# A change to a kernel

A Trainium2 kernel in raw Bass. Each change is traced through the code before it is run; then its result is given, and at the end why.

## The inputs

From the reference program:

~~~python
kernel_name = 'mk_perceiver_d1_seqx_r4_1ae3d5'
~~~

The reference program's inputs, by name, type and shape:

~~~text
x: float32 [2, 64, 256]
ctx_1024: float32 [2, 1024, 256]
L0_xattn_Wq: float32 [256, 1024]
L0_xattn_Wkv: float32 [256, 2048]
L0_xattn_null_key: float32 [64]
L0_xattn_null_value: float32 [64]
L0_xattn_Wout: float32 [1024, 256]
L0_xattn_bout: float32 [256]
L0_attn_Wq: float32 [256, 256]
L0_attn_Wk: float32 [256, 256]
L0_attn_Wv: float32 [256, 512]
L0_attn_Wg: float32 [256, 512]
L0_attn_Wgk1: float32 [256, 16]
L0_attn_Wgk2: float32 [16, 256]
L0_attn_bgk2: float32 [256]
L0_attn_Wo: float32 [512, 256]
L0_attn_g_norm_weight: float32 [128]
L0_ffn_wg: float32 [256, 8]
L0_ffn_fc1_w: float32 [8, 1024, 256]
L0_ffn_fc1_b: float32 [8, 1024]
L0_ffn_fc2_w: float32 [8, 1024, 256]
L0_ffn_fc2_b: float32 [8, 256]
L0_ffn_ln_gamma: float32 [256]
L0_ffn_ln_beta: float32 [256]
~~~

## The kernel

This version passes the check below. Parts that the changes do not touch are left out, as marked.

~~~python
from contextlib import ExitStack
import numpy as np
import concourse.bass as bass
from concourse import mybir
F32 = mybir.dt.float32
F32R = mybir.dt.float32r
BF16 = mybir.dt.bfloat16
F16 = mybir.dt.float16
U32 = mybir.dt.uint32
ALU = mybir.AluOpType
ACT = mybir.ActivationFunctionType
AX = mybir.AxisListType
P = 128
B, S, D = 2, 64, 256
NK = 1024
H, DH = 16, 64
INNER = H * DH
DC = D // P
CK = 256
NC = NK // CK
KT = CK // P
G = 2
HG = H // G
PG = HG // 2
NPAIR = H // 2
PK = PG // KT
LH, LDK, LDV, LR = 4, 64, 128, 16
UNIT = 1024.0
SCORE_SCALE = DH ** -0.5 / UNIT ** 2
LEVELS = [32, 16, 8, 4, 2, 1]
NL = len(LEVELS)
GATE_NORM = 16.0
E, FH = 8, 1024
FC = FH // P
N_TOK = B * S
EX = E + 4
CAP = 2 * int(1.25 * ((N_TOK + E - 1) // E))
SLOTS = 64
LN_EPS = 1e-5
GATE_EPS = 1.1920929e-07
assert B * S == P and CAP <= SLOTS
C_EYE, C_ONES, C_STRICT, C_IOTA8, C_FIRST, C_MASK, C_DECAY, C_SLOT = 0, 128, 256, 384, 392, 400, 784, 1552
C_WIDTH = C_SLOT + E * SLOTS
def shape_constants():
# ... lines 45 to 51 left out
    for n, half in enumerate(LEVELS):
        block, right = t // (2 * half), t // half % 2 == 1
        edge = block * 2 * half + half
        cols = t[right]
        same = block[:, None] == block[None, cols]
        c[:, C_MASK + n * 64:C_MASK + (n + 1) * 64] = same & ~right[:, None]
        u, at = t[:, None], t[None, :]
        in_right = (u >= edge[None, :]) & (u <= at)
        in_left = (u > at) & (u < edge[None, :])
        c[:, C_DECAY + n * P:C_DECAY + (n + 1) * P] = np.where(right[None, :], in_right, in_left)
    c[:, C_SLOT:] = np.arange(1, E * SLOTS + 1)
    return c
def block_kernel(nc, a, out):
    with ExitStack() as whole:
        def sem(name):
            return whole.enter_context(nc.semaphore(name))
        def alloc(stack, name, shape, dt=F32):
            return stack.enter_context(nc.sbuf_tensor(name, shape, dt))
        ps = whole.enter_context(nc.psum_tensor("ps", [P, 8, 512], F32))
        def keep(name, shape, dt=F32):
            return alloc(whole, name, shape, dt)
        const = keep("const", [P, C_WIDTH])
        eye = const[:, C_EYE:C_EYE + P]
        strict = const[:, C_STRICT:C_STRICT + P]
        ones = const[:, C_ONES:C_ONES + P]
        iota8 = const[:, C_IOTA8:C_IOTA8 + E]
        first_slot = const[:, C_FIRST:C_FIRST + E]
        slot_no = const[:, C_SLOT:C_SLOT + E * SLOTS]
        minus_half = keep("minus_half", [P, LH])
        eps = keep("eps", [P, 2])
        warmer = keep("warmer", [P, 512], BF16)
        strict_b = keep("strict_b", [P, P], BF16)
        ones_b = keep("ones_b", [P, P], BF16)
        x0 = keep("x0", [P, D])
        x1 = keep("x1", [P, D + EX])
        x2 = keep("x2", [P, D])
        xn = keep("xn", [P, D])
        xnT = keep("xnT", [P, DC, P])
        bout = keep("bout", [P, D])
        gamma = keep("gamma", [P, D])
        beta = keep("beta", [P, D])
        gnorm = keep("gnorm", [P, LDV])
        stat = keep("stat", [P, 4, 16])
        w_lq = keep("w_lq", [P, DC, LH * LDK])
        w_lk = keep("w_lk", [P, DC, LH * LDK])
        w_lv = keep("w_lv", [P, DC, LH * LDV])
        w_lg = keep("w_lg", [P, DC, LH * LDV])
        w_lo = keep("w_lo", [P, LH, D + EX])
        w_loT = keep("w_loT", [P, DC, LH * LDV])
        w_rc = keep("w_rc", [P, DC, EX])
        route = keep("route", [P, EX])
        w_gk2 = keep("w_gk2", [32, LH * LDK])
        w_gkT = xn[0:LR]
        gk_bias = x2
        gk_mean = keep("gk_mean", [32, 2])
# ... lines 107 to 110 left out
        w_k_stage = alloc(attn_a, "w_k_stage", [P, G * KT, DC, PK * P])
        stage_t = alloc(attn_a, "stage_t", [P, 2, DC, CK])
        stage_n = alloc(attn_a, "stage_n", [P, 2, KT, D])
        w_k_h = alloc(attn_a, "w_k_h", [P, G * KT, DC, PK * P], F32R)
        w_k_l = alloc(attn_a, "w_k_l", [P, G * KT, DC, PK * P], F32R)
# ... lines 116 to 120 left out
        NE = 4
# ... lines 122 to 142 left out
        for e in range(E):
            w1.append(keep(f"w1_{e}", [P, DC, FH]))
            w2.append(keep(f"w2_{e}", [P, FC, D]))
        lin = ExitStack()
        qk = alloc(lin, "qk", [P, 2, 2 * (P + LEVELS[0])])
        gate = alloc(lin, "gate", [P, 4, LH * LDK])
        lv = alloc(lin, "lv", [P, LH * LDV])
        silu = alloc(lin, "silu", [P, LH * LDV])
        gate_h = alloc(lin, "gate_h", [P, 2, P], F32R)
        gate_l = alloc(lin, "gate_l", [P, 2, P], F32R)
        spans = alloc(lin, "spans", [P, NL * P], F32R)
        loT = alloc(lin, "loT", [P, 4, P])
        sides = alloc(lin, "sides", [P, 2, NL, P])
        fused_room = sides[:].rearrange("p j l t -> p (j l t)")
        w_fused = fused_room[:, 0:DC * D].rearrange("p (c n) -> p c n", c=DC)
        x1T = alloc(lin, "x1T", [P, DC, P])
        att = alloc(lin, "att", [P, LH, P])
        lo = sides[:].rearrange("p j n t -> p (j n t)").rearrange("p (k d) -> p k d", d=LH * LDV)
        lstat = alloc(lin, "lstat", [P, 4, LH])
        lin.close()
        moe = whole
        top = alloc(moe, "top", [P, E])
        top_idx = alloc(moe, "top_idx", [P, E], U32)
        below = alloc(moe, "below", [P, E])
        top_exp = alloc(moe, "top_exp", [P, E])
        gate_sum = alloc(moe, "gate_sum", [P, 4])
        gates = alloc(moe, "gates", [P, 2])
        pick = alloc(moe, "pick", [P, 2, E], BF16)
        kept = alloc(moe, "kept", [P, 2, E])
        place = alloc(moe, "place", [P, 2, E])
        picked = alloc(moe, "picked", [P, 2, E])
        slot = alloc(moe, "slot", [P, 2])
        fin = alloc(moe, "fin", [P, 2, D])
        xc = fin[:, 0]
        xn_h = alloc(moe, "xn_h", [P, D], F32R)
        xn_l = alloc(moe, "xn_l", [P, D], F32R)
        onehot = alloc(moe, "onehot", [P, E * SLOTS], F32R)
        gated = alloc(moe, "gated", [P, 2, E * SLOTS])
        gatedT = alloc(moe, "gatedT", [P, E // 2, P])
        xd = alloc(moe, "xd", [P, DC, E * SLOTS])
        hid = alloc(moe, "hid", [P, FH])
        hu = alloc(moe, "hu", [P, FC, 2, CAP])
        ht = alloc(moe, "ht", [P, FC, 2, CAP])
        hT = alloc(moe, "hT", [P, 2, FC, 2, SLOTS])
        ysb = alloc(moe, "ysb", [P, 2, D])
        ld_x = sem("ld_x")
        ld_eye = sem("ld_eye")
        ld_const = sem("ld_const")
        half_ready = sem("half_ready")
        eps_ready = sem("eps_ready")
        aggr_ready = sem("aggr_ready")
        warmer_ready = sem("warmer_ready")
        ld_wq = [sem(f"ld_wq{half}") for half in range(2)]
        ld_wk = [sem(f"ld_wk{i}") for i in range(G * KT)]
        ld_ctx = [sem(f"ld_ctx{n}") for n in range(B * NC)]
        ld_ctxT = [sem(f"ld_ctxT{n}") for n in range(B * NC)]
        ld_null = sem("ld_null")
        ld_null_v = sem("ld_null_v")
        ld_wv = sem("ld_wv")
        ld_lin = sem("ld_lin")
        ld_small = sem("ld_small")
        ld_exp = [sem(f"ld_exp{e}") for e in range(E)]
        st_out = sem("st_out")
        dve_seq = sem("dve_seq")
        act_seq = sem("act_seq")
        var_ready = sem("var_ready")
        rstd_ready = sem("rstd_ready")
        xn_ready = sem("xn_ready")
# ... lines 211 to 236 left out
        el_ready = sem("el_ready")
        esum_ready = sem("esum_ready")
        mix_done = sem("mix_done")
        mixT_ready = sem("mixT_ready")
        mixT_last = sem("mixT_last")
        den_psum = sem("den_psum")
        share_ready = sem("share_ready")
        o_psum = sem("o_psum")
        o_ready = sem("o_ready")
        wo_psum = sem("wo_psum")
        x0_ready = sem("x0_ready")
        x1_ready = sem("x1_ready")
        gk_centred = sem("gk_centred")
        fused_psum = sem("fused_psum")
        fused_ready = sem("fused_ready")
        x1T_psum = sem("x1T_psum")
        x1T_ready = sem("x1T_ready")
        logit_ready = sem("logit_ready")
        lq_psum = sem("lq_psum")
        lq_ready = sem("lq_ready")
        spans_ready = sem("spans_ready")
        sides_ready = sem("sides_ready")
        hT_zero = sem("hT_zero")
        logit_psum = sem("logit_psum")
        qk_psum = sem("qk_psum")
# ... lines 262 to 311 left out
        out_ready = sem("out_ready")
        units = [(b, c, g) for b in range(B) for c in range(NC) for g in range(G)]
        NU = len(units)
        STEPS = NU * KT
        AHEAD = KT + 1
        def mix_bank(half, g):
            return 2 * half + g
        K_BANK, S_BANK = 4, 6
        NULL_BANK = 5
        Q_BANK = (1, 0, 2, 3)
        SPREAD_BANK = (6, 7, 1, 0)
        Y_BANK = (2, 5)
        def den_bank(g):
            return (4, 6)[g]
        def value_bank(g):
            return (5, 7)[g]
        def w_k_piece(w, i):
            return w[:, i]
        block = whole.enter_context(nc.Block())
        @block.sync
        def _(sp):
            def load_ctxT(n):
                if n >= 2:
                    if n == 2:
                        sp.wait_ge(first_ready, 1)
                    else:
                        sp.wait_ge(ctxT_ready, n - 2)
                sp.dma_start(stage_t[:, n % 2], a["ctxT"][n]).then_inc(ld_ctxT[n], 16)
            def load_ctx(n):
                if n >= 2:
                    sp.wait_ge(ctx_ready, n - 1)
                sp.dma_start(stage_n[:, n % 2], a["ctx"][n]).then_inc(ld_ctx[n], 16)
            def chunked(name, p=P):
                return a[name].rearrange("(c p) n -> p c n", p=p)
            def in_each_row(name):
                return a[name].rearrange("(o d) -> o d", o=1).broadcast_to([P, a[name].shape[0]])
            sp.dma_start(x0[:], a["x"]).then_inc(ld_x, 16)
            def load_wk(i):
                sp.dma_start(w_k_piece(w_k_stage, i), a["Wk"][i]).then_inc(ld_wk[i], 16)
            sp.dma_start(w_q[:, 0], a["Wq"][0]).then_inc(ld_wq[0], 16)
            load_wk(0)
            load_ctxT(0)
            sp.wait_ge(ld_x, 16)
            sp.dma_start(w_q[:, 1], a["Wq"][1]).then_inc(ld_wq[1], 16)
# ... lines 356 to 358 left out
            load_wk(2)
            sp.wait_ge(ld_ctxT[0], 16)
            load_wk(3)
            sp.wait_ge(ld_wq[1], 16)
# ... lines 363 to 389 left out
            sp.dma_start(w_lg[:], chunked("lWg")).then_inc(ld_lin, 16)
            sp.dma_start(w_lo[:, :, 0:D], chunked("lWo")).then_inc(ld_lin, 16)
            sp.dma_start(w_loT[:], chunked("lWoT")).then_inc(ld_lin, 16)
            sp.wait_ge(xnT_psum, 1)
# ... lines 394 to 396 left out
            sp.dma_start(w_route[:], chunked("wg")).then_inc(ld_lin, 16)
            for n in range(4, B * NC):
                load_ctx(n)
                if n + 1 < B * NC:
                    load_ctxT(n + 1)
            for e in range(E):
                if e == 0:
                    sp.wait_ge(ctx_ready, B * NC)
                    sp.wait_ge(ctxT_ready, B * NC - 1)
                if e == 1:
                    sp.wait_ge(k_psum, STEPS)
# ... lines 408 to 410 left out
                if e == 7:
                    sp.wait_ge(wo_psum, 1)
                sp.dma_start(w1[e][:], a["fc1T"][e].rearrange("(c p) n -> p c n", p=P)).then_inc(ld_exp[e], 16)
                sp.dma_start(w2[e][:], a["fc2"][e].rearrange("(c p) n -> p c n", p=P)).then_inc(ld_exp[e], 16)
            sp.wait_ge(out_ready, 1)
            sp.dma_start(out, fin[:, 1, :]).then_inc(st_out, 16)
            sp.wait_ge(st_out, 16)
        @block.gpsimd
        def _(pool):
            nc.gpsimd.memset(warmer[:], 0.5).then_inc(warmer_ready, 1)
            nc.gpsimd.memset(minus_half[:], -0.5).then_inc(half_ready, 1)
            nc.gpsimd.memset(eps[:, 0:1], LN_EPS).then_inc(eps_ready, 1)
            nc.gpsimd.memset(x1[:, D:D + EX], 0.0).then_inc(x1_ready, 1)
            nc.gpsimd.memset(eps[:, 1:2], 4.0 * LN_EPS).then_inc(eps_ready, 1)
            pool.wait_ge(half_ready, 1)
            def low_part(dst, full, high):
                return nc.gpsimd.tensor_tensor(dst, full, high.bitcast(F32), ALU.subtract)
            def split_wk(i):
                pool.wait_ge(ld_wk[i], 16)
                nc.gpsimd.tensor_copy(w_k_piece(w_k_h, i), w_k_piece(w_k_stage, i)).then_inc(wk_high[i], 1)
                pool.wait_ge(wk_high[i], 1)
                low_part(w_k_piece(w_k_l, i), w_k_piece(w_k_stage, i), w_k_piece(w_k_h, i)).then_inc(wk_ready[i], 1)
            def high_ctxT(n):
                pool.wait_ge(ld_ctxT[n], 16)
                if n >= 2:
                    pool.wait_ge(k_psum, G * KT * (n - 1))
                nc.gpsimd.tensor_copy(ctxT_h[:, n % 2], stage_t[:, n % 2]).then_inc(ctxT_high, 1)
            def high_ctx(n):
                pool.wait_ge(ld_ctx[n], 16)
                if n >= 2:
                    pool.wait_ge(mix_done, G * KT * (n - 1))
                nc.gpsimd.tensor_copy(ctx_h[:, n % 2], stage_n[:, n % 2]).then_inc(ctx_high, 1)
            def low_ctxT(n):
                pool.wait_ge(ctxT_high, n)
                low_part(ctxT_l[:, n % 2], stage_t[:, n % 2], ctxT_h[:, n % 2]).then_inc(ctxT_ready, 1)
            def low_ctx(n):
                pool.wait_ge(ctx_high, n + 1)
                low_part(ctx_l[:, n % 2], stage_n[:, n % 2], ctx_h[:, n % 2]).then_inc(ctx_ready, 1)
            for n in range(3):
                if n == 0:
                    pool.wait_ge(var_ready, 1)
                    nc.gpsimd.tensor_tensor(stat[:, 0, 9:10], stat[:, 0, 8:9], minus_half[:, 0:1],
                                            ALU.pow).then_inc(rstd_ready, 1)
                    split_wk(1)
# ... lines 455 to 457 left out
                    low_ctxT(1)
                    high_ctx(0)
                    low_ctx(0)
                    for n in range(1, B * NC):
                        if n + 1 < B * NC:
                            high_ctxT(n + 1)
                            low_ctxT(n + 1)
                        high_ctx(n)
                        low_ctx(n)
                    pool.wait_ge(ld_const, 16)
                    nc.gpsimd.tensor_copy(strict_b[:], strict).then_inc(triangle_ready, 1)
                    nc.gpsimd.tensor_copy(ones_b[:], ones).then_inc(triangle_ready, 1)
                    pool.wait_ge(wo_psum, 1)
                    nc.gpsimd.memset(w_rc[:, :, E:EX], -1.0 / D).then_inc(w_rc_ready, 1)
                    nc.gpsimd.tensor_copy(spans[:], const[:, C_DECAY:C_DECAY + NL * P]).then_inc(spans_ready, 1)
                if n == 2:
                    pool.wait_ge(rstd_ready, 3)
                    nc.gpsimd.memset(hT[:].rearrange("p n c e s -> p (n c e) s")[:, :, CAP:SLOTS], 0.0).then_inc(hT_zero, 1)
        @block.scalar
        def _(act):
            seq = [0]
            def link(ins):
                seq[0] += 1
                ins.then_inc(act_seq, 1)
                act.wait_ge(act_seq, seq[0])
            def copy(dst, src, done):
                nc.scalar.activation(dst, src, ACT.Copy).then_inc(done, 1)
            def deviation(n, made):
                act.wait_ge(aggr_ready, made)
                act.wait_ge(eps_ready, 2)
                link(nc.scalar.activation(stat[:, n, 8:9], stat[:, n, 7:8], ACT.Ln, bias=eps[:, 0:1]))
                nc.scalar.activation(stat[:, n, 9:10], stat[:, n, 8:9], ACT.Exp, scale=-0.5).then_inc(rstd_ready, 1)
            def split_wk(i):
                act.wait_ge(ld_wk[i], 16)
                copy(w_k_piece(w_k_h, i), w_k_piece(w_k_stage, i), wk_high[i])
            def query_tanh(m):
                act.wait_ge(q_psum, m + 1)
                src = ps[:, Q_BANK[m], 0:CK].rearrange("p (h d) -> p h d", d=DH)
                nc.scalar.activation(queries[:, 4 * m:4 * m + 4], src.unsqueeze(2).broadcast_to([P, 4, 2, DH]), ACT.Tanh,
                                     scale=stat[:, 0, 9:10]).then_inc(q_tanh, 1)
            def high_queries(m):
                act.wait_ge(qT_psum, m + 1)
                g, j = m // 2, 2 * (m % 2)
                nc.scalar.activation(q_two[:, g, :, 0, j:j + 2, :].rearrange("p r j t -> p r (j t)"),
                                     ps[:, SPREAD_BANK[m]].rearrange("p (r n) -> p r n", r=2), ACT.Copy,
                                     scale=UNIT).then_inc(q_high, 1)
            def keys_tanh(kp):
# ... lines 505 to 511 left out
                for r in range(2):
                    rows = slice(64 * r, 64 * r + 64)
                    nc.scalar.activation(keys[rows, u % 2, PK * i:PK * (i + 1), r],
                                         full[rows].rearrange("p (j n) -> p j n", j=PK), ACT.Copy,
                                         scale=UNIT).then_inc(k_high, 1)
            nc.scalar.dma_start(eye, a["eye"]).then_inc(ld_eye, 16)
            split_wk(0)
            act.wait_ge(rstd_ready, 1)
# ... lines 520 to 528 left out
            def exponentials(s):
                act.wait_ge(s_psum, s + 1)
                r = s % NE
                if s >= NE:
                    act.wait_ge(mix_done, s - NE + 1)
                full = ps[:, S_BANK + s % 2]
                nc.scalar.activation(ex_h[:, r], full, ACT.Exp, scale=SCORE_SCALE)
                nc.scalar.activation(full, full, ACT.Exp, scale=SCORE_SCALE).then_inc(e_ready, 1)
# ... lines 537 to 569 left out
            def decay_exp(bank):
                nc.scalar.activation(ps[:, bank], ps[:, bank], ACT.Exp, scale=1.0 / GATE_NORM).then_inc(dec_ready, 1)
# ... lines 572 to 607 left out
            act.wait_ge(rstd_ready, 3)
            nc.scalar.activation(xn[:], xc, ACT.Copy, scale=stat[:, 2, 9:10]).then_inc(xn_ready, 1)
            nc.scalar.activation(xn_h[:], xc, ACT.Copy, scale=stat[:, 2, 9:10]).then_inc(xnh_ready, 1)
            for c in range(DC):
                act.wait_ge(xd_psum, c + 1)
# ... lines 613 to 638 left out
        def _(dve):
            V = nc.vector
            seq = [0]
            def link(ins):
                seq[0] += 1
                ins.then_inc(dve_seq, 1)
                dve.wait_ge(dve_seq, seq[0])
            def norm_stats(n, src):
                link(V.bn_stats(stat[:, n, 0:6], src))
                if n:
                    V.bn_aggr(stat[:, n, 6:8], stat[:, n, 0:6]).then_inc(aggr_ready, 1)
                    return
                link(V.bn_aggr(stat[:, n, 6:8], stat[:, n, 0:6]))
                V.tensor_scalar(stat[:, n, 8:9], stat[:, n, 7:8], LN_EPS, None, ALU.add).then_inc(var_ready, 1)
            def normalise(n, dst, src):
                dve.wait_ge(rstd_ready, n + 1)
                return V.tensor_scalar(dst, src, stat[:, n, 6:7], stat[:, n, 9:10], ALU.subtract, ALU.mult)
            def low_part(dst, full, high):
                return V.tensor_tensor(dst, full, high.bitcast(F32), ALU.subtract)
            def split_wk(i):
                dve.wait_ge(wk_high[i], 1)
                low_part(w_k_piece(w_k_l, i), w_k_piece(w_k_stage, i), w_k_piece(w_k_h, i)).then_inc(wk_ready[i], 1)
            def low_queries(m):
                dve.wait_ge(q_high, m + 1)
                g, j = m // 2, 2 * (m % 2)
                high, low = [q_two[:, g, :, part, j:j + 2, :].rearrange("p r j t -> p r (j t)") for part in range(2)]
                V.scalar_tensor_tensor(out=low, in0=ps[:, SPREAD_BANK[m]].rearrange("p (r n) -> p r n", r=2),
                                       scalar=UNIT, in1=high, op0=ALU.mult, op1=ALU.subtract).then_inc(q_ready, 1)
            def low_keys(kp):
                u, i = divmod(kp, KT)
                for r in range(2):
                    mine, other = slice(64 * r, 64 * r + 64), slice(64 - 64 * r, 128 - 64 * r)
                    dve.wait_ge(k_high, 2 * kp + r + 1)
                    V.scalar_tensor_tensor(out=keys[other, u % 2, PK * i:PK * (i + 1), r],
                                           in0=ps[mine, K_BANK + kp % 2].rearrange("p (j n) -> p j n", j=PK), scalar=UNIT,
                                           in1=keys[mine, u % 2, PK * i:PK * (i + 1), r], op0=ALU.mult,
                                           op1=ALU.subtract).then_inc(k_ready, 1)
            def evacuate(u):
                b, c, g = units[u]
                dve.wait_ge(mix_done, KT * (u + 1))
                for half in range(DC):
                    V.tensor_copy(mixT[:, half, HG * g:HG * (g + 1), b, :],
                                  ps[:, mix_bank(half, g)].rearrange("p (h q) -> p h q", q=S)).then_inc(mixT_ready, 1)
            def add_to_sum(s):
                b, c, g = units[s // KT]
                total = ex_sum[:, HG * g:HG * (g + 1), b, :]
                src = ps[:, S_BANK + s % 2].rearrange("p (h q) -> p h q", q=S)
                if c == 0 and s % KT == 0:
                    V.tensor_copy(total, src).then_inc(esum_ready, 1)
                else:
                    dve.wait_ge(esum_ready, s)
                    V.tensor_tensor(total, total, src, ALU.add).then_inc(esum_ready, 1)
            dve.wait_ge(ld_x, 16)
            link(V.bn_stats(stat[:, 0, 0:6], x0[:]))
            link(V.bn_aggr(stat[:, 0, 6:8], stat[:, 0, 0:6]))
            V.tensor_scalar(xn[:], x0[:], stat[:, 0, 6:7], None, ALU.subtract).then_inc(xn_ready, 1)
            V.tensor_scalar(stat[:, 0, 8:9], stat[:, 0, 7:8], LN_EPS, None, ALU.add).then_inc(var_ready, 1)
            dve.wait_ge(xnT_psum, 1)
            V.tensor_copy(xnT[:], ps[:, 0, 0:DC * P].rearrange("p (c t) -> p c t", c=DC)).then_inc(xnT_ready, 1)
            split_wk(0)
            dve.wait_ge(ld_ctxT[0], 16)
            V.tensor_copy(ctxT_h[:, 0], stage_t[:, 0]).then_inc(first_high, 1)
            dve.wait_ge(first_high, 1)
            low_part(ctxT_l[:, 0], stage_t[:, 0], ctxT_h[:, 0]).then_inc(first_ready, 1)
            low_queries(0)
            low_queries(1)
# ... lines 705 to 709 left out
            def low_exponentials(s):
                r = s % NE
                dve.wait_ge(e_ready, s + 1)
                if s >= NE:
                    dve.wait_ge(mix_done, s - NE + 1)
                low_part(ex_l[:, r], ps[:, S_BANK + s % 2], ex_h[:, r]).then_inc(el_ready, 1)
            for s in range(KT):
                low_exponentials(s)
# ... lines 718 to 720 left out
            for u in range(1, NU):
# ... lines 722 to 728 left out
                if u == NU - 2:
                    dve.wait_ge(ld_lin, 16 * 10)
                    link(V.tensor_reduce(gk_mean[0:LR, 0:1], w_gkT, AX.X, ALU.add))
                    link(V.tensor_scalar(gk_mean[0:LR, 1:2], gk_mean[0:LR, 0:1], 1.0 / D, None, ALU.mult))
                    V.tensor_scalar(w_gkT, w_gkT, gk_mean[0:LR, 1:2], None, ALU.subtract).then_inc(gk_centred, 1)
                if u == 4:
                    dve.wait_ge(nk_tanh, 1)
                    link(V.tensor_scalar(null_two[:], null_kt[:], UNIT, None, ALU.mult))
                    V.scalar_tensor_tensor(out=null_two[DH:P], in0=null_kt[DH:P], scalar=UNIT, in1=null_two[DH:P],
                                           op0=ALU.mult, op1=ALU.subtract).then_inc(nk_ready, 1)
                if u >= 2 and units[u - 2][1] == NC - 1:
                    evacuate(u - 2)
            dve.wait_ge(ld_small, 16 * (5 + E))
# ... lines 742 to 749 left out
            for g in range(G):
                mine = mixedT[:, PG * g:PG * (g + 1)]
                dve.wait_ge(o_psum, g + 1)
                link(V.scalar_tensor_tensor(out=mine, in0=null_ex[:, PG * g:PG * (g + 1)], scalar=null_v[:],
                                            in1=ps[:, value_bank(g)].rearrange("p (j t) -> p j t", t=P), op0=ALU.mult,
                                            op1=ALU.add))
                dve.wait_ge(share_ready, g + 1)
                V.tensor_tensor(mine, mine, share[:, g], ALU.mult).then_inc(o_ready, 1)
            dve.wait_ge(wo_psum, 1)
            norm_stats(1, ps[:, 2, 0:D])
            V.tensor_copy(x1[:, 0:D], ps[:, 2, 0:D]).then_inc(x1_ready, 1)
            dve.wait_ge(aggr_ready, 1)
            dve.wait_ge(fused_psum, 1)
            normalise(1, xn[:], ps[:, 2, 0:D]).then_inc(xn_ready, 1)
            dve.wait_ge(w_sum_psum, 1)
            V.scalar_tensor_tensor(out=w_rc[:, :, 0:E], in0=ps[:, 7, 0:E].unsqueeze(1).broadcast_to([P, DC, E]), scalar=-1.0 / D,
                                   in1=w_route[:], op0=ALU.mult, op1=ALU.add).then_inc(w_rc_ready, 1)
            dve.wait_ge(xnT_psum, 2)
            V.tensor_copy(xnT[:], ps[:, 0, 0:DC * P].rearrange("p (c t) -> p c t", c=DC)).then_inc(xnT_ready, 1)
            dve.wait_ge(logit_psum, 1)
            for pair in range(2):
                half = slice(pair * P, (pair + 1) * P)
                V.scalar_tensor_tensor(out=gate[:, 3, half], in0=ps[:, 3, D + pair * P:D + (pair + 1) * P],
                                       scalar=stat[:, 1, 9:10], in1=gk_bias[:, half], op0=ALU.mult,
                                       op1=ALU.add).then_inc(logit_ready, 1)
            def split_gate(pair):
                half = slice(pair * P, (pair + 1) * P)
                dve.wait_ge(gln_ready, pair + 1)
                link(V.scalar_tensor_tensor(out=gate[:, 3, half], in0=gate[:, 3, half], scalar=0.0, in1=gate[:, 2, half],
                                            op0=ALU.min, op1=ALU.subtract))
                link(V.tensor_copy(gate_h[:, pair], gate[:, 3, half]))
                low_part(gate_l[:, pair], gate[:, 3, half], gate_h[:, pair]).then_inc(g_ready, 1)
            split_gate(0)
            split_gate(1)
            dve.wait_ge(lq_psum, 1)
            V.tensor_scalar(qk[:, :, P:2 * P], ps[:, 1, 0:2 * P].rearrange("p (j t) -> p j t", j=2), LDK ** -0.5, None,
                            ALU.mult).then_inc(lq_ready, 1)
            dve.wait_ge(lq_ready, 1)
            dve.wait_ge(lk_ready, 1)
            def decayed_sides(pair, n, dec):
                half = LEVELS[n]
                chosen = qk[:, pair, 0:2 * (P + half)].rearrange("p (w x) -> p w x", w=2)[:, :, 0:P]
                chosen = chosen.rearrange("p w (m y) -> p w m y", y=2 * half)[:, :, :, 0:half]
                V.tensor_tensor(sides[:, pair, n].rearrange("p (m w l) -> p w m l", w=2, l=half),
                                dec.rearrange("p (m w l) -> p w m l", w=2, l=half), chosen, ALU.mult).then_inc(sides_ready, 1)
            for pair in range(2):
                dve.wait_ge(dec_ready, pair + 1)
                for n in range(4):
                    decayed_sides(pair, n, ps[:, 6 + pair, n * P:(n + 1) * P])
            dve.wait_ge(dec_ready, 3)
            for pair in range(2):
                for n in range(4, NL):
                    at = (2 * pair + n - 4) * P
                    decayed_sides(pair, n, ps[:, 3, at:at + P])
            dve.wait_ge(own_psum, 1)
            own = ps[:, 4:6].rearrange("p b f -> p (b f)").rearrange("p (h y) -> p h y", y=256)
            V.tensor_tensor(att[:], own[:, :, 0:P], eye.unsqueeze(1).broadcast_to([P, LH, P]), ALU.mult).then_inc(att_ready, 1)
            for n, half in enumerate(LEVELS):
                dve.wait_ge(lev_psum, 1 + n // 4)
                both = ps[:, 0:2] if n < 4 else ps[:, 6:8]
                src = both.rearrange("p b f -> p (b f)").rearrange("p (h k q) -> p h k q", k=4, q=64)[:, :, n % 4]
                src = src.rearrange("p h (m l) -> p h m l", l=half)
                mask = const[:, C_MASK + 64 * n:C_MASK + 64 * n + 64].bitcast(U32).rearrange("p (m l) -> p m l", l=half)
                mask = mask.unsqueeze(1).broadcast_to([P, LH, 64 // half, half])
                dst = att[:].rearrange("p h (m w l) -> p h m w l", w=2, l=half)[:, :, :, 1, :]
                dve.wait_ge(att_ready, n + 1)
                V.copy_predicated(dst, mask, src).then_inc(att_ready, 1)
            dve.wait_ge(gtanh_ready, 1)
            link(V.scalar_tensor_tensor(out=silu[:], in0=silu[:], scalar=1.0, in1=ps[:, 2], op0=ALU.add,
                                        op1=ALU.mult))
            V.tensor_tensor(lo[:, 1].rearrange("p (h d) -> p h d", d=LDV),
                            silu[:].rearrange("p (h d) -> p h d", d=LDV),
                            gnorm[:].unsqueeze(1).broadcast_to([P, LH, LDV]), ALU.mult).then_inc(gain_ready, 1)
            dve.wait_ge(lr_ready, 1)
            dve.wait_ge(gain_ready, 1)
            for h in range(LH):
                V.scalar_tensor_tensor(out=lo[:, 2, h * LDV:(h + 1) * LDV],
                                       in0=ps[:, h // 2, (h % 2) * LDV:(h % 2 + 1) * LDV],
                                       scalar=lstat[:, 2, h:h + 1], in1=lo[:, 1, h * LDV:(h + 1) * LDV],
                                       op0=ALU.mult, op1=ALU.mult).then_inc(lo_ready, 1)
            dve.wait_ge(route_ready, 1)
            logits = route[:, 0:E]
# ... lines 832 to 835 left out
            dve.wait_ge(sqx_ready, 1)
            V.tensor_scalar(xc, ps[:, 4, 0:D], route[:, E:E + 1], None, ALU.add).then_inc(xc_ready, 1)
            dve.wait_ge(loc_psum, 1)
            places = ps[:, 2, 0:2 * E].rearrange("p (k e) -> p k e", k=2)
# ... lines 840 to 847 left out
            def one_hot(cols):
                link(V.tensor_scalar(onehot[:, cols], slot_no[:, cols], slot[:, 0:1], None, ALU.is_equal))
                V.scalar_tensor_tensor(out=onehot[:, cols], in0=slot_no[:, cols], scalar=slot[:, 1:2],
                                       in1=onehot[:, cols].bitcast(F32), op0=ALU.is_equal, op1=ALU.add).then_inc(oh_ready, 1)
            one_hot(slice(0, P))
            dve.wait_ge(xnh_ready, 1)
            V.scalar_tensor_tensor(out=xn_l[:], in0=xc, scalar=stat[:, 2, 9:10], in1=xn_h[:].bitcast(F32), op0=ALU.mult,
                                   op1=ALU.subtract).then_inc(xn_split, 1)
            V.tensor_scalar(below[:], top[:], top[:, 0:1], None, ALU.subtract).then_inc(below_ready, 1)
            V.tensor_tensor(x2[:], ps[:, 4, 0:D], beta[:], ALU.add).then_inc(x2_ready, 1)
            one_hot(slice(P, E * SLOTS))
# ... lines 859 to 866 left out
            def gated_one_hot():
                for k in range(2):
                    ins = V.tensor_scalar(gated[:, k], slot_no, slot[:, k:k + 1], gates[:, k:k + 1], ALU.is_equal,
                                          ALU.mult)
                link(ins)
                V.tensor_tensor(gated[:, 0], gated[:, 0], gated[:, 1], ALU.add).then_inc(gated_ready, 1)
            dve.wait_ge(hT_zero, 1)
            def bias_and_silu(n):
# ... lines 875 to 883 left out
                for half in range(2):
# ... lines 885 to 888 left out
                    V.scalar_tensor_tensor(out=hT[:, n % 2, chunks, :, 0:CAP], in0=ht[:, chunks], scalar=1.0,
                                           in1=hu[:, chunks], op0=ALU.add, op1=ALU.mult).then_inc(hT_ready, 1)
            def rows_out(n):
                dve.wait_ge(y_psum, n + 1)
                if n >= 2:
                    dve.wait_ge(c_psum, n - 1)
                V.scalar_tensor_tensor(out=ysb[:, n % 2], in0=ps[:, Y_BANK[n % 2], 0:D], scalar=0.5, in1=b2[:, n],
                                       op0=ALU.mult, op1=ALU.add).then_inc(y_ready, 1)
            bias_and_silu(0)
            gated_one_hot()
# ... lines 899 to 912 left out
            V.scalar_tensor_tensor(out=fin[:, 1], in0=fin[:, 0], scalar=stat[:, 3, 9:10], in1=x2[:],
                                   op0=ALU.mult, op1=ALU.add).then_inc(out_ready, 1)
        @block.tensor
        def _(pe):
            MM = nc.tensor.matmul
            def warm(n, bank):
                for _ in range(n):
                    MM(ps[:, bank], warmer[:, 0:P], warmer[:], start=True, stop=True)
            def transpose_xn(n):
                pe.wait_ge(xn_ready, n + 1)
                for c in range(DC):
                    last = nc.tensor.transpose(ps[:, 0, c * P:(c + 1) * P], xn[:, c * P:(c + 1) * P], eye)
                last.then_inc(xnT_psum, 1)
            def split_product(dst, lhs, rhs, start, stop):
                parts = [(0, 0), (0, 1), (1, 0)]
                for m, (i, j) in enumerate(parts):
                    last = MM(dst, lhs[i], rhs[j], start=start and m == 0, stop=stop and m == len(parts) - 1)
                return last
# ... lines 931 to 978 left out
            def denominators(g):
                pe.wait_ge(ld_const, 16)
                pe.wait_ge(esum_ready, STEPS - (G - 1 - g) * KT)
                for j in range(PG):
                    for r in range(2):
                        h = HG * g + 2 * j + r
                        last = MM(ps[64 * r:64 * r + 64, den_bank(g), j * P:(j + 1) * P], ones[:, 0:DH],
                                  ex_sum[:, h].rearrange("p b q -> p (b q)"), start=True, stop=True)
                last.then_inc(den_psum, 1)
# ... lines 988 to 1001 left out
            def output(g):
                if g == 0:
                    pe.wait_ge(x0_ready, 1)
                    pe.wait_ge(mixT_last, DC)
                    MM(ps[:, 2, 0:D], eye, x0[:], start=True, stop=False)
                pe.wait_ge(o_ready, g + 1)
                for n in range(4 * g, 4 * g + 4):
                    last = MM(ps[:, 2, 0:D], mixedT[:, n], w_out[:, n], start=False, stop=n == FC - 1)
                if g == G - 1:
                    last.then_inc(wo_psum, 1)
            def project_queries(g):
                pe.wait_ge(ld_wq[g], 16)
                for half in range(2):
                    cols = slice(half * CK, (half + 1) * CK)
                    for c in range(DC):
                        last = MM(ps[:, Q_BANK[2 * g + half], 0:CK], xnT[:, c], w_q[:, g, c, cols], start=c == 0, stop=c == DC - 1)
                    last.then_inc(q_psum, 1)
            def spread_queries(m):
                pe.wait_ge(q_tanh, m + 1)
                for k in range(4):
                    at = 2 * (k % 2) + k // 2
                    last = nc.tensor.transpose(ps[:, SPREAD_BANK[m], at * P:(at + 1) * P],
                                               queries[:, 4 * m + k].rearrange("p o d -> p (o d)"), eye)
                last.then_inc(qT_psum, 1)
            def null_scores(g):
                pe.wait_ge(nk_ready, 1)
                if g:
                    pe.wait_ge(null_ready, g)
                for part in range(2):
                    for r in range(2):
                        last = MM(ps[64 * r:64 * r + 64, NULL_BANK], null_two[:],
                                  q_two[:, g, r, part].rearrange("p j t -> p (j t)"), start=part == 0, stop=part == 1)
                last.then_inc(null_psum, 1)
            pe.wait_ge(warmer_ready, 1)
            warm(7, 7)
            pe.wait_ge(ld_eye, 16)
            transpose_xn(0)
            warm(2, 7)
# ... lines 1040 to 1076 left out
            denominators(1)
            weighted_sum(STEPS - 1)
            values(0)
            values(1)
            output(0)
            output(1)
            pe.wait_ge(ld_lin, 16 * 10)
            pe.wait_ge(ld_const, 16)
            pe.wait_ge(gk_centred, 1)
            for c in range(DC):
                last = MM(ps[:, 6, c * D:(c + 1) * D], w_gkT[:, c * P:(c + 1) * P], w_gk2[0:LR], start=True, stop=True)
            last.then_inc(fused_psum, 1)
            pe.wait_ge(x1_ready, 2)
            for c in range(DC):
                last = nc.tensor.transpose(ps[:, 4, c * P:(c + 1) * P], x1[:, c * P:(c + 1) * P], eye)
            last.then_inc(x1T_psum, 1)
            for c in range(DC):
                last = MM(ps[:, 7, 0:E], ones, w_route[:, c], start=c == 0, stop=c == DC - 1)
            last.then_inc(w_sum_psum, 1)
            transpose_xn(1)
            pe.wait_ge(fused_ready, 1)
            pe.wait_ge(x1T_ready, 1)
            for c in range(DC):
                last = MM(ps[:, 3, D:2 * D], x1T[:, c], w_fused[:, c], start=c == 0, stop=c == DC - 1)
            last.then_inc(logit_psum, 1)
            pe.wait_ge(xnT_ready, 2)
            def query_or_key(w, weight, j):
                for c in range(DC):
                    last = MM(ps[:, (1, 5)[w], j * P:(j + 1) * P], weight[:, c, j * P:(j + 1) * P],
                              xnT[:, c], start=c == 0, stop=c == DC - 1)
                return last
# ... lines 1108 to 1111 left out
            def decay_sums(dst, pair, cols):
                MM(dst, gate_h[:, pair], spans[:, cols], start=True, stop=False)
                return MM(dst, gate_l[:, pair], spans[:, cols], start=False, stop=True)
            pe.wait_ge(spans_ready, 1)
            pe.wait_ge(g_ready, 1)
            decay_sums(ps[:, 6], 0, slice(0, 4 * P)).then_inc(dec_psum, 1)
            MM(ps[:, 2], xnT[:, 0], w_lg[:, 0], start=True, stop=False)
            pe.wait_ge(g_ready, 2)
            pe.wait_ge(w_rc_ready, 2)
# ... lines 1121 to 1123 left out
            last.then_inc(dec_psum, 1)
            MM(ps[:, 2], xnT[:, 1], w_lg[:, 1], start=False, stop=True).then_inc(g_psum, 1)
            pe.wait_ge(lq_ready, 1)
            pe.wait_ge(lk_ready, 1)
# ... lines 1128 to 1133 left out
            def level(pair, n):
                half = LEVELS[n]
                bank, at = (0 if n < 4 else 6), 256 * pair + 64 * (n % 4)
                for r in range(2):
                    rows = slice(64 * r, 64 * r + 64)
                    right = sides[rows, pair, n].rearrange("p (m w l) -> p m w l", w=2, l=half)[:, :, 1, :]
                    last = MM(ps[:, bank + r, at:at + 64], sides[rows, pair, n], right, start=True, stop=True)
                return last
            for n in range(4):
# ... lines 1143 to 1152 left out
            last.then_inc(lev_psum, 1)
            MM(ps[:, 3], xnT[:, 0], w_lv[:, 0], start=True, stop=False)
            MM(ps[:, 3], xnT[:, 1], w_lv[:, 1], start=False, stop=True).then_inc(v_psum, 1)
            pe.wait_ge(att_ready, 1)
            def route_weights(heads):
                for h in heads:
                    for c in range(DC):
                        last = MM(ps[:, 5, h * EX:(h + 1) * EX], w_loT[:, c, h * LDV:(h + 1) * LDV], w_rc[:, c],
                                  start=c == 0, stop=c == DC - 1)
                return last
            route_weights((0, 1))
            pe.wait_ge(v_ready, 1)
            for h in range(LH):
                pe.wait_ge(att_ready, NL + 1)
                last = MM(ps[:, h // 2, (h % 2) * LDV:(h % 2 + 1) * LDV], att[:, 2 * (h % 2) + h // 2], lv[:, h * LDV:(h + 1) * LDV],
                          start=True, stop=True)
                if h % 2:
                    last.then_inc(lo_psum, 1)
            MM(ps[:, 4, 0:D + EX], eye, x1[:], start=True, stop=False)
            for c in range(DC):
                MM(ps[:, 4, D:D + EX], x1T[:, c], w_rc[:, c], start=False, stop=False,
                   skip_group_check=True)
            route_weights((2, 3)).then_inc(w_lr_psum, 1)
            for h in range(LH):
                pe.wait_ge(lo_ready, h + 1)
                last = nc.tensor.transpose(ps[:, 6 + h // 2, (h % 2) * P:(h % 2 + 1) * P], lo[:, 2, h * P:(h + 1) * P], eye)
                if h % 2:
                    last.then_inc(loT_psum, 1)
            for h in range(LH):
                pe.wait_ge(loT_ready, h // 2 + 1)
                if h == 0:
                    pe.wait_ge(w_lr_ready, 1)
                last = MM(ps[:, 4, 0:D + EX], loT[:, h], w_lo[:, h], start=False, stop=h == LH - 1)
            last.then_inc(lw_psum, 1)
            warm(3, 7)
            pe.wait_ge(triangle_ready, 2)
            pe.wait_ge(pick_ready, 1)
            MM(ps[:, 2, 0:2 * E], strict_b[:], pick[:].rearrange("p k e -> p (k e)"), start=True, stop=False,
               skip_group_check=True)
            MM(ps[:, 2, E:2 * E], ones_b[:], pick[:, 0], start=False, stop=True, skip_group_check=True).then_inc(loc_psum, 1)
            warm(8, 7)
            def dispatch(dst, c, cols):
                MM(dst, xn_h[:, c * P:(c + 1) * P], onehot[:, cols], start=True, stop=False)
                return MM(dst, xn_l[:, c * P:(c + 1) * P], onehot[:, cols], start=False, stop=True)
            pe.wait_ge(xn_ready, 3)
            pe.wait_ge(oh_ready, 1)
            for c in range(DC):
                MM(ps[:, (6, 5)[c], 0:P], xn[:, c * P:(c + 1) * P], onehot[:, 0:P].bitcast(F32), start=True,
                   stop=True).then_inc(xd_psum, 1)
            def up(n):
                for j in range(2):
                    pe.wait_ge(ld_exp[2 * n + j], 32)
                for half in range(2):
                    if n:
                        pe.wait_ge(hid_ready, 2 * (n - 1) + half + 1)
                    for c in range(DC):
                        if n == 0:
                            pe.wait_ge(xd_ready, c + 1)
                        for j in range(2):
                            e = 2 * n + j
                            last = MM(ps[SLOTS * j:SLOTS * (j + 1), half], xd[:, c, e * SLOTS:(e + 1) * SLOTS],
                                      w1[e][:, c, half * 512:(half + 1) * 512], start=c == 0, stop=c == DC - 1)
                    last.then_inc(f1_psum, 1)
            def turn(n):
                for half in range(2):
                    pe.wait_ge(hid_ready, 2 * n + half + 1)
                    if n:
                        pe.wait_ge(hu_ready, 2 * (n - 1) + half + 1)
                    for c in range(4):
                        last = nc.tensor.transpose(ps[:, 6 + half, c * P:(c + 1) * P],
                                                   hid[:, (4 * half + c) * P:(4 * half + c + 1) * P], eye)
                    last.then_inc(hidT_psum, 1)
            def down(n):
                pe.wait_ge(hT_ready, 2 * n + 2)
                if n >= 2:
                    pe.wait_ge(y_ready, n - 1)
                for c in range(FC):
                    for j in range(2):
                        last = MM(ps[SLOTS * j:SLOTS * (j + 1), Y_BANK[n % 2], 0:D], hT[:, n % 2, c, j], w2[2 * n + j][:, c],
                                  start=c == 0, stop=c == FC - 1)
                last.then_inc(y_psum, 1)
            def combine(n):
                pe.wait_ge(y_ready, n + 1)
                if n == 0:
                    pe.wait_ge(gatedT_ready, 1)
                MM(ps[:, 4, 0:D], gatedT[:, n], ysb[:, n % 2], start=False, stop=n == E // 2 - 1).then_inc(c_psum, 1)
            up(0)
            pe.wait_ge(x2_ready, 1)
            MM(ps[:, 4, 0:D], eye, xn[:], start=True, stop=False)
            pe.wait_ge(xn_split, 1)
            pe.wait_ge(oh_ready, 2)
            for c in range(DC):
                dispatch(ps[:, (3, 5)[c], 0:E * SLOTS - P], c, slice(P, E * SLOTS)).then_inc(xd_psum, 1)
            turn(0)
            pe.wait_ge(xd_ready, 4)
            up(1)
            pe.wait_ge(gated_ready, 1)
            for n in range(E // 2):
                last = nc.tensor.transpose(ps[:, 3, n * P:(n + 1) * P], gated[:, 0, n * P:(n + 1) * P], eye)
            last.then_inc(gatedT_psum, 1)
            down(0)
            turn(1)
            up(2)
# ... lines 1256 to 1265 left out
_PLAIN = {
# ... lines 1267 to 1271 left out
def kernel(**inputs):
# ... lines 1273 to 1276 left out
    arrays["x"] = v["x"].reshape(P, D)
    ctx = v["ctx_1024"].reshape(B * NC, KT, P, D)
    arrays["ctx"] = ctx.transpose(0, 2, 1, 3)
    arrays["ctxT"] = ctx.reshape(B * NC, CK, DC, P).transpose(0, 3, 2, 1)
    arrays["Wq"] = v["L0_xattn_Wq"].reshape(DC, P, G, INNER // G).transpose(2, 1, 0, 3)
    arrays["Wk"] = v["L0_xattn_Wkv"][:, :INNER].reshape(DC, P, G * KT, PK * P).transpose(2, 1, 0, 3)
# ... lines 1283 to 1287 left out
    null_k[:] = np.tile(v["L0_xattn_null_key"], 2)[:, None]
    arrays["null_k"], arrays["null_v"] = null_k, np.tile(v["L0_xattn_null_value"], 2)[:, None]
# ... lines 1290 to 1293 left out
    for name, x in arrays.items():
        feed[f"in_{name}"] = x = np.ascontiguousarray(x)
        a[name] = nc.dram_tensor(f"in_{name}", x.shape, mybir.dt.from_np(x.dtype), kind="ExternalInput").ap()
    out = nc.dram_tensor("out_x", (P, D), F32, kind="ExternalOutput").ap()
# ... lines 1298 to 1301 left out
~~~

## The check

Each version is built for the chip and then run in the instruction-level simulator with its race detector on. The run must end, and the outputs must be finite and agree with the reference within bounds. A version can fail by a data race, a semaphore race, a deadlock, NaN or inf, wrong values, a read of memory that it has not written, or a refusal by the build. The simulator fills memory that was never written with NaN and refuses most reads of bytes that still belong to an earlier tile.

## Change 1, to the kernel above

~~~diff
--- before.py
+++ after.py
@@ -83,7 +83,8 @@
         strict_b = keep("strict_b", [P, P], BF16)
         ones_b = keep("ones_b", [P, P], BF16)
         x0 = keep("x0", [P, D])
-        x1 = keep("x1", [P, D + EX])
+        x1 = keep("x1", [P, D])
+        eye_r = keep("eye_r", [P, P], F32R)
         x2 = keep("x2", [P, D])
         xn = keep("xn", [P, D])
         xnT = keep("xnT", [P, DC, P])
@@ -156,6 +157,8 @@
         fused_room = sides[:].rearrange("p j l t -> p (j l t)")
         w_fused = fused_room[:, 0:DC * D].rearrange("p (c n) -> p c n", c=DC)
         x1T = alloc(lin, "x1T", [P, DC, P])
+        x1_h = alloc(lin, "x1_h", [P, D + EX], F32R)
+        x1_l = alloc(lin, "x1_l", [P, D], F32R)
         att = alloc(lin, "att", [P, LH, P])
         lo = sides[:].rearrange("p j n t -> p (j n t)").rearrange("p (k d) -> p k d", d=LH * LDV)
         lstat = alloc(lin, "lstat", [P, 4, LH])
@@ -184,7 +187,7 @@
         hu = alloc(moe, "hu", [P, FC, 2, CAP])
         ht = alloc(moe, "ht", [P, FC, 2, CAP])
         hT = alloc(moe, "hT", [P, 2, FC, 2, SLOTS])
-        ysb = alloc(moe, "ysb", [P, 2, D])
+        ysb = w_lo[:, 0:2, 0:D]
         ld_x = sem("ld_x")
         ld_eye = sem("ld_eye")
         ld_const = sem("ld_const")
@@ -194,8 +197,8 @@
         warmer_ready = sem("warmer_ready")
         ld_wq = [sem(f"ld_wq{half}") for half in range(2)]
         ld_wk = [sem(f"ld_wk{i}") for i in range(G * KT)]
-        ld_ctx = [sem(f"ld_ctx{n}") for n in range(B * NC)]
-        ld_ctxT = [sem(f"ld_ctxT{n}") for n in range(B * NC)]
+        ld_ctx = [sem(f"ld_ctx{n}") for n in range(2)]
+        ld_ctxT = [sem(f"ld_ctxT{n}") for n in range(2)]
         ld_null = sem("ld_null")
         ld_null_v = sem("ld_null_v")
         ld_wv = sem("ld_wv")
@@ -246,6 +249,9 @@
         wo_psum = sem("wo_psum")
         x0_ready = sem("x0_ready")
         x1_ready = sem("x1_ready")
+        x1_high = sem("x1_high")
+        x1_split = sem("x1_split")
+        eye_ready = sem("eye_ready")
         gk_centred = sem("gk_centred")
         fused_psum = sem("fused_psum")
         fused_ready = sem("fused_ready")
@@ -336,11 +342,11 @@
                         sp.wait_ge(first_ready, 1)
                     else:
                         sp.wait_ge(ctxT_ready, n - 2)
-                sp.dma_start(stage_t[:, n % 2], a["ctxT"][n]).then_inc(ld_ctxT[n], 16)
+                sp.dma_start(stage_t[:, n % 2], a["ctxT"][n]).then_inc(ld_ctxT[n % 2], 16)
             def load_ctx(n):
                 if n >= 2:
                     sp.wait_ge(ctx_ready, n - 1)
-                sp.dma_start(stage_n[:, n % 2], a["ctx"][n]).then_inc(ld_ctx[n], 16)
+                sp.dma_start(stage_n[:, n % 2], a["ctx"][n]).then_inc(ld_ctx[n % 2], 16)
             def chunked(name, p=P):
                 return a[name].rearrange("(c p) n -> p c n", p=p)
             def in_each_row(name):
@@ -420,7 +426,6 @@
             nc.gpsimd.memset(warmer[:], 0.5).then_inc(warmer_ready, 1)
             nc.gpsimd.memset(minus_half[:], -0.5).then_inc(half_ready, 1)
             nc.gpsimd.memset(eps[:, 0:1], LN_EPS).then_inc(eps_ready, 1)
-            nc.gpsimd.memset(x1[:, D:D + EX], 0.0).then_inc(x1_ready, 1)
             nc.gpsimd.memset(eps[:, 1:2], 4.0 * LN_EPS).then_inc(eps_ready, 1)
             pool.wait_ge(half_ready, 1)
             def low_part(dst, full, high):
@@ -431,12 +436,12 @@
                 pool.wait_ge(wk_high[i], 1)
                 low_part(w_k_piece(w_k_l, i), w_k_piece(w_k_stage, i), w_k_piece(w_k_h, i)).then_inc(wk_ready[i], 1)
             def high_ctxT(n):
-                pool.wait_ge(ld_ctxT[n], 16)
+                pool.wait_ge(ld_ctxT[n % 2], 16 * (n // 2 + 1))
                 if n >= 2:
                     pool.wait_ge(k_psum, G * KT * (n - 1))
                 nc.gpsimd.tensor_copy(ctxT_h[:, n % 2], stage_t[:, n % 2]).then_inc(ctxT_high, 1)
             def high_ctx(n):
-                pool.wait_ge(ld_ctx[n], 16)
+                pool.wait_ge(ld_ctx[n % 2], 16 * (n // 2 + 1))
                 if n >= 2:
                     pool.wait_ge(mix_done, G * KT * (n - 1))
                 nc.gpsimd.tensor_copy(ctx_h[:, n % 2], stage_n[:, n % 2]).then_inc(ctx_high, 1)
@@ -467,7 +472,10 @@
                     pool.wait_ge(ld_const, 16)
                     nc.gpsimd.tensor_copy(strict_b[:], strict).then_inc(triangle_ready, 1)
                     nc.gpsimd.tensor_copy(ones_b[:], ones).then_inc(triangle_ready, 1)
+                    pool.wait_ge(ld_eye, 16)
+                    nc.gpsimd.tensor_copy(eye_r[:], eye).then_inc(eye_ready, 1)
                     pool.wait_ge(wo_psum, 1)
+                    nc.gpsimd.memset(x1_h[:, D:D + EX], 0.0).then_inc(x1_split, 1)
                     nc.gpsimd.memset(w_rc[:, :, E:EX], -1.0 / D).then_inc(w_rc_ready, 1)
                     nc.gpsimd.tensor_copy(spans[:], const[:, C_DECAY:C_DECAY + NL * P]).then_inc(spans_ready, 1)
                 if n == 2:
@@ -766,6 +774,9 @@
                                    in1=w_route[:], op0=ALU.mult, op1=ALU.add).then_inc(w_rc_ready, 1)
             dve.wait_ge(xnT_psum, 2)
             V.tensor_copy(xnT[:], ps[:, 0, 0:DC * P].rearrange("p (c t) -> p c t", c=DC)).then_inc(xnT_ready, 1)
+            dve.wait_ge(x1_ready, 1)
+            V.tensor_copy(x1_h[:, 0:D], x1[:]).then_inc(x1_high, 1)
+            dve.wait_ge(x1_high, 1)
             dve.wait_ge(logit_psum, 1)
             for pair in range(2):
                 half = slice(pair * P, (pair + 1) * P)
@@ -801,6 +812,7 @@
                 for n in range(4, NL):
                     at = (2 * pair + n - 4) * P
                     decayed_sides(pair, n, ps[:, 3, at:at + P])
+            low_part(x1_l[:], x1[:], x1_h[:, 0:D]).then_inc(x1_split, 1)
             dve.wait_ge(own_psum, 1)
             own = ps[:, 4:6].rearrange("p b f -> p (b f)").rearrange("p (h y) -> p h y", y=256)
             V.tensor_tensor(att[:], own[:, :, 0:P], eye.unsqueeze(1).broadcast_to([P, LH, P]), ALU.mult).then_inc(att_ready, 1)
@@ -1086,7 +1098,7 @@
             for c in range(DC):
                 last = MM(ps[:, 6, c * D:(c + 1) * D], w_gkT[:, c * P:(c + 1) * P], w_gk2[0:LR], start=True, stop=True)
             last.then_inc(fused_psum, 1)
-            pe.wait_ge(x1_ready, 2)
+            pe.wait_ge(x1_ready, 1)
             for c in range(DC):
                 last = nc.tensor.transpose(ps[:, 4, c * P:(c + 1) * P], x1[:, c * P:(c + 1) * P], eye)
             last.then_inc(x1T_psum, 1)
@@ -1168,7 +1180,10 @@
                           start=True, stop=True)
                 if h % 2:
                     last.then_inc(lo_psum, 1)
-            MM(ps[:, 4, 0:D + EX], eye, x1[:], start=True, stop=False)
+            pe.wait_ge(eye_ready, 1)
+            pe.wait_ge(x1_split, 2)
+            MM(ps[:, 4, 0:D + EX], eye_r[:], x1_h[:], start=True, stop=False)
+            MM(ps[:, 4, 0:D], eye_r[:], x1_l[:], start=False, stop=False, skip_group_check=True)
             for c in range(DC):
                 MM(ps[:, 4, D:D + EX], x1T[:, c], w_rc[:, c], start=False, stop=False,
                    skip_group_check=True)
@@ -1238,8 +1253,9 @@
                 MM(ps[:, 4, 0:D], gatedT[:, n], ysb[:, n % 2], start=False, stop=n == E // 2 - 1).then_inc(c_psum, 1)
             up(0)
             pe.wait_ge(x2_ready, 1)
-            MM(ps[:, 4, 0:D], eye, xn[:], start=True, stop=False)
             pe.wait_ge(xn_split, 1)
+            MM(ps[:, 4, 0:D], eye_r[:], xn_h[:], start=True, stop=False)
+            MM(ps[:, 4, 0:D], eye_r[:], xn_l[:], start=False, stop=False)
             pe.wait_ge(oh_ready, 2)
             for c in range(DC):
                 dispatch(ps[:, (3, 5)[c], 0:E * SLOTS - P], c, slice(P, E * SLOTS)).then_inc(xd_psum, 1)
~~~

### Trace

1. Hunks in order.
   - `x1` shrinks to `[P, D]`; new kept `eye_r` `[P, P]` F32R.
   - `x1_h` `[P, 268]` and `x1_l` `[P, 256]`, both F32R, join the `lin` stack between `x1T` and `att`.
   - `ysb` becomes a view `w_lo[:, 0:2, 0:D]`.
   - `ld_ctx`, `ld_ctxT` drop from 8 to 2 semaphores each; loads index `n % 2`; pool waits become `16 * (n // 2 + 1)`.
   - New semaphores `x1_high`, `x1_split`, `eye_ready`.
   - Pool loses the `x1[:, D:D + EX]` memset, gains the `eye_r` copy and the memset of `x1_h[:, D:D + EX]`.
   - Vector gains the `x1_h` copy and the `x1_l` subtraction.
   - Tensor: `x1_ready` wait 2 to 1; the fp32 identity product into bank 4 becomes two F32R products, twice.

2. Space. EX = 12, so `x1` loses 48 bytes per partition and `eye_r` adds 512. The old `moe` stack ended with `ysb`, 2048 bytes, now gone. `lin` grows by 1072 + 1024 but is closed before `moe` is allocated. Summing printed shapes without padding: `lin` now ends near 29296 bytes from its base, while `moe` ends near 34176 (36224 before). That peak shrinks; the attention stack's total cannot be formed because its lines are left out, and its base moves by only 464 without padding.

3. Do the new `lin` tensors collide in time with `moe` tensors on the same bytes? From the base: `x1T` 24064–25088, `x1_h` 25088–26160, `x1_l` 26160–27184, `att` 27184–29232, `lstat` to 29296. In `moe`: `ht` 23424–25984, `hT` 25984–34176. The earliest toucher is the pool memset of `hT`, after `pool.wait_ge(rstd_ready, 3)`. The third normalisation concerns `xc`, made from `ps[:, 4, 0:D]` after the products that end in `lw_psum`. The Tensor reads of `x1_h`, `x1_l` and `att` precede that increment, and the Trainium skill (the TensorE page) states that matmuls start and end in program order. `lstat` is consumed by `lo_ready`, which also precedes `lw_psum`. `ht` is written later still. Ordered.

4. Could attention buffers still occupy the new bytes when `x1_h` is first written? The pool memset follows `pool.wait_ge(wo_psum, 1)`; the Vector copy follows `dve.wait_ge(wo_psum, 1)` earlier in its stream. `wo_psum` ends the attention output, so its inputs are spent. The same point guards the printed `spans` copy.

5. Shared load semaphores, B*NC = 8. For `ctx`: n = 0 and n = 1 wait for 16 on semaphores 0 and 1. Load 2 needs `ctx_ready` 1, incremented by `low_ctx(0)`, which follows `high_ctx(0)` and its wait at 16. Only then does semaphore 0 climb to 32, and `high_ctx(2)` waits for 32. Middle: load 5 waits `ctx_ready` 4, so `low_ctx(3)` is done; semaphore 1 goes from 32 to 48, and `high_ctx(5)` waits 16*3 = 48. Last: n = 7 waits 64 on semaphore 1, the sum of loads 1, 3, 5, 7. Never are two loads in flight on one semaphore, so the skill's DMA page warning about partial counts from two transfers does not bite.

6. For `ctxT`: pool handles n >= 1 and Vector handles n = 0. Vector's `dve.wait_ge(ld_ctxT[0], 16)` leads to `first_ready`, and load 2 waits `first_ready` 1, so that wait is ordered before the second increment. The queue's own `sp.wait_ge(ld_ctxT[0], 16)` is issued before load 2. Load 3 waits `ctxT_ready` 1, which is `low_ctxT(1)`; `high_ctxT(3)` waits 32 on semaphore 1. Load 7 waits `ctxT_ready` 5, hence `low_ctxT(5)`; its consumer waits 64. Counts agree. Sync lines 363–389 are left out, so any further use of these lists there cannot be judged.

7. Removed memset and its wait. `x1_ready` had two increments, pool and Vector; the Vector copy `V.tensor_copy(x1[:, 0:D], ...)` remains, and the transposes wait for 1. They read columns 0 to 255 only, all written by that copy. The columns formerly zeroed are now `x1_h[:, 256:268]`, written by the pool memset.

8. `x1_h` and `x1_l` by Vector: `dve.wait_ge(x1_ready, 1)` covers the read of `x1`; the copy increments `x1_high`, and `dve.wait_ge(x1_high, 1)` covers the later `low_part`. The skill's VectorE page warns that the pipeline flush does not make a same-engine read safe; both reads here have semaphores. `low_part` increments `x1_split`, as does the memset; the total is 2 and Tensor waits for 2, so either order of arrival means both. Vector's wait on `x1_high` carries the copy into that chain.

9. Is a cycle possible? `low_part` comes after `dec_ready` 3 and before `own_psum`, needing nothing from the later Tensor stream. Pool's memset needs `wo_psum` only; the `eye_r` copy needs `ld_eye`. Tensor's waits on `eye_ready` and `x1_split` come after `att_ready`, long after those points. No cycle.

10. Operands. Both sides of each new product are F32R, as `dispatch` has it. `eye_r` is an F32R copy made on pool, like `w_k_h`. The memset writes zero into an F32R view on pool in SBUF; whether the builder objects to that dtype is not settled by the Trainium skill, and it remains a small doubt. 268 columns fit the 512 of a bank.

11. Bank 4 accumulation. The first product with `start=True` writes 0:268, setting bits on every column; `x1_l` adds onto 0:256; `x1T` by `w_rc` adds onto 256:268; `loT` adds onto all. The subset products carry `skip_group_check=True`. Prior users are read out: `own` is consumed before `att_ready` 1. The later pair `xn_h`, `xn_l` covers 0:256 twice and `combine` keeps that range. High plus low preserves nearly all fp32 bits against exact ones.

12. Order for that later pair: `x2_ready` ends the Vector read of bank 4, and `xn_split` follows both `xnh_ready` and the `xn_l` write. Both waits precede the products.

13. `ysb` in `w_lo`: the last readers are the `loT[:, h], w_lo[:, h]` products before `lw_psum`; `rows_out(0)` waits `y_psum` 1, a later Tensor completion. Reuse at n = 2 still waits `c_psum` 1. `w_lo` is kept, so nothing else shares it. Slicing the view by `n % 2` gives `[P, 256]` as before.

14. Weighing: no fault was found. The riskiest access is the first write of `ysb` over `w_lo`, closed by `dve.wait_ge(y_psum, n + 1)`; next are the parity semaphores, closed by `sp.wait_ge(ctx_ready, n - 1)` and the `first_ready` and `ctxT_ready` waits. The F32R memset and unprinted uses of the shortened lists are the residual doubts. The forecast is that the version passes.

Verdict before the run: it passes the check (chance of passing: 86 in 100).

### Result

The version was refused by the build.

~~~text
AssertionError: memset: ap has dtype dt.float32r, which MEMSET cannot write (the compiler back end fails NEFF generation with NCC_IXCG864, an ISA check); memset a float32 bitcast of the access pattern instead, ap.bitcast(dt.float32), which fills it with the constant's float32 bits (a float32r matmul truncates the low 12 mantissa bits of whatever the tile holds)
  line 1314, in kernel: block_kernel(nc, a, out)
  line 424, in block_kernel: @block.gpsimd
  line 478, in _: nc.gpsimd.memset(x1_h[:, D:D + EX], 0.0).then_inc(x1_split, 1)
~~~

## Trying a fix

Step 10 of the trace already held this doubt: the zero fill of `x1_h[:, D:D + EX]` goes through an access pattern of dtype float32r, which MEMSET cannot write, and the message names that very call at line 478. The repair tried here fills the same 12 columns through a float32 bitcast.

~~~diff
--- before.py
+++ after.py
@@ -476,5 +476,5 @@
                     nc.gpsimd.tensor_copy(eye_r[:], eye).then_inc(eye_ready, 1)
                     pool.wait_ge(wo_psum, 1)
-                    nc.gpsimd.memset(x1_h[:, D:D + EX], 0.0).then_inc(x1_split, 1)
+                    nc.gpsimd.memset(x1_h[:, D:D + EX].bitcast(F32), 0.0).then_inc(x1_split, 1)
                     nc.gpsimd.memset(w_rc[:, :, E:EX], -1.0 / D).then_inc(w_rc_ready, 1)
                     nc.gpsimd.tensor_copy(spans[:], const[:, C_DECAY:C_DECAY + NL * P]).then_inc(spans_ready, 1)
~~~

The bitcast keeps the bytes, the shape and the increment, so the two counts of `x1_split` stand, and zero has the same bits in both dtypes. No other printed memset writes an F32R tensor. The refusal came while the pool stream was built, so faults in the Vector or Tensor streams could still be hidden, such as a check that each F32R operand was written as F32R. The identity products with F32R on both sides follow the form of `dispatch`. Chance of passing: 80 in 100.

The patched version passed the check.

The run confirms that the zero fill through `.bitcast(F32)` builds and that the whole change then passes; it was not run on a chip. The patch cures the fault: the same 12 columns get the same zeros, with the increment of `x1_split` in its place. It gives up no overlap and no part of the change. Copying from a zeroed F32 tile with `tensor_copy`, as `eye_r` is filled, is another possible place to mend.

## Why change 1 failed

The deciding rule comes from the message: MEMSET may not write through a float32r access pattern, and the builder tests that dtype before any instruction runs, so neither the order of events nor the value 0.0 plays a part. Before the change the zeroed columns lay in `x1`, declared by `keep` with the default F32. Moving them kept the opcode and changed the operand's dtype.

On a chip. The build refuses this version, so no program exists and nothing reaches a chip.

The trace in hindsight. Step 10 met the right line and left the builder's answer open as "a small doubt". The precedent it named beside that line, `eye_r` made "like `w_k_h`", is a `tensor_copy` and says nothing of a memset. Step 14 then listed the F32R memset as a residual doubt and still forecast a pass.

The printed code offered a warning. Every other printed memset writes F32 or BF16: `warmer`, `minus_half`, `eps`, the old `x1` columns, `w_rc` and `hT`. Every other printed write into F32R storage is a copy, an activation, or an arithmetic or compare instruction. So no printed line of the passing kernel supported a memset into F32R.

The patched version passed with only the access pattern of that memset altered, so its run showed no second fault behind the refusal. The deciding steps that hold are 5 and 6 on the shared load semaphores, 8 on the split of `x1`, 11 on bank 4 and 13 on `ysb`.

To carry over. When a change moves a constant fill into a float32r tile, check that the filling opcode may write the dtype of its access pattern: MEMSET may not write through a float32r pattern but may fill the same bytes through a float32 bitcast, and a `tensor_copy` into another float32r tile is no precedent for it.
